# A change to a kernel

A Trainium2 kernel in raw Bass. Each change is traced through the code before it is run; then its result is given, and at the end why.

## The inputs

From the reference program:

~~~python
kernel_name = 'mk_conv_seq_d2_conv_nhwc512_r2_5fb94e'
~~~

The reference program's inputs, by name, type and shape:

~~~text
x: float32 [4, 32, 32, 256]
L0_conv_ln_g: float32 [256]
L0_conv_ln_b: float32 [256]
L0_conv_wq: float32 [256, 256]
L0_conv_bq: float32 [256]
L0_conv_wv: float32 [256, 256]
L0_conv_bv: float32 [256]
L0_conv_dw_w: float32 [256, 1, 7, 7]
L0_conv_dw_b: float32 [256]
L0_conv_pw_w: float32 [2, 256, 1, 1]
L0_conv_mq_w: float32 [256, 256]
L0_conv_mq_b: float32 [256]
L0_conv_mk_w: float32 [256, 256]
L0_conv_mk_b: float32 [256]
L0_conv_mv_w: float32 [256, 256]
L0_conv_mv_b: float32 [256]
L0_conv_mo_w: float32 [256, 256]
L0_conv_mo_b: float32 [256]
L0_conv_mlp_w: float32 [256, 256]
L0_conv_mlp_b: float32 [256]
L1_conv_w_theta: float32 [256, 32]
L1_conv_b_theta: float32 [32]
L1_conv_w_phi: float32 [256, 32]
L1_conv_b_phi: float32 [32]
L1_conv_w_g: float32 [256, 128]
L1_conv_b_g: float32 [128]
L1_conv_w_o: float32 [128, 256]
L1_conv_b_o: float32 [256]
L1_conv_sigma: float32 []
~~~

## The kernel

This version passes the check below. Parts that the changes do not touch are left out, as marked.

~~~python
from contextlib import ExitStack
import numpy as np
import concourse.bass as bass
from concourse import mybir
F32 = mybir.dt.float32
F32R = mybir.dt.float32r
I32 = mybir.dt.int32
ALU = mybir.AluOpType
ACT = mybir.ActivationFunctionType
AX = mybir.AxisListType
P = 128
B, H, W, C = 4, 32, 32, 256
HW = H * W
NT = HW // P
CB = C // P
R, KS = 2, 7
HG_, WG_ = H // R, W // R
S_ = HG_ * WG_
NH = 8
HD = C // NH
HQ = P // HD
NHG = NH // HQ
NJ = HW // C
# ... lines 24 to 27 left out
HALF = HW // 2
# ... lines 29 to 32 left out
K_ID = 0
# ... lines 34 to 48 left out
    def __init__(self, sem, per, unit=1):
        self.sem, self.per, self.unit = sem, per, unit
    def at(self, b, n):
        assert 1 <= n <= self.per
        return (b * self.per + n) * self.unit
# ... lines 54 to 56 left out
        self.empty, self.full, self.done = earlier, earlier + 1, earlier + 1
class Ring:
    def __init__(self, tiles, filled, drained, order):
        self.order = order
# ... lines 61 to 71 left out
    at = UNITS * b + s - back
# ... lines 73 to 80 left out
def in_front(b, s, stage):
    slots_of = FRONT_SLOTS_OF_1 if b == 0 else FRONT_SLOTS
    return b + 1 < B and slots_of.get(stage) == s
# ... lines 84 to 103 stand in the diff
            order += [("mlp", m, 0, jp) for jp in range(2)] * post
        if s == 2 and b:
            order += [("vh", b)] * cur
# ... lines 107 to 149 left out
    order = []
    for b, s in slots():
        for half in range(2):
# ... lines 153 to 158 left out
    order = []
# ... lines 160 to 167 left out
def build(nc, a, out):
# ... lines 169 to 172 left out
    with ctx:
        def sb(name, shape, dt=F32):
            return ctx.enter_context(nc.sbuf_tensor(name, shape, dt))
        def sem(name):
            return ctx.enter_context(nc.semaphore(name))
        consts = sb("consts", [P, K_M32])
        ident = consts[:, K_ID:K_ID + P]
        refs = consts[:, K_REF:K_REF + 4]
        wq = sb("wq", [P, CB, C])
# ... lines 182 to 184 left out
        mo = sb("mo", [P, CB, C])
        mlp = sb("mlp", [P, CB, C])
        w_tp = sb("w_tp", [P, CB, 4 * C8])
        w_g = sb("w_g", [P, CB, C2])
        w_o = sb("w_o", [P, C])
# ... lines 190 to 196 stand in the diff
        bq_c, bv_c = cols[:, 0, 0:2], cols[:, 0, 2:4]
        mqb_c, mkb_c = cols[:, 1, 4:6], cols[:, 1, 6:8]
# ... lines 199 to 202 left out
        bqh_c, bkh_c = cols[:, 0, 22:24], cols[:, 0, 24:26]
        conv_w = sb("conv_w", [P, 8, TAPS, TAPS, 32])
# ... lines 205 to 210 stand in the diff
        corners = sb("corners", [P, 2, 2, 2 * C])
        qpad = sb("qpad", [P, 4, PLANE, PLANE])
# ... lines 213 to 223 left out
        k_parts = cstack[:, 0].rearrange("p k r x -> p (k r x)")[:, 0:2 * NHG * S_].rearrange(
# ... lines 225 to 228 left out
        k_st = sb("k_st", [P, 2, HQ, NHG, S_], F32R)
        q_st = sb("q_st", [P, NH, HW], F32R)
        vh = sb("vh", [P, 2, C])
# ... lines 232 to 235 left out
        att = sb("att", [P, NHG, HW])
# ... lines 237 to 242 left out
        zt = sb("zt", [P, CB, HW])
        th_st = sb("th_st", [P, HW], F32R)
        ph_st = sb("ph_st", [P, S_], F32R)
# ... lines 246 to 256 left out
        m32 = tmp[:, 3328:3328 + 32]
        t_mq = zt[:, 0, 0:512].rearrange("p (t c) -> p t c", t=2)
# ... lines 259 to 264 stand in the diff
        qpad1 = att[:].rearrange("p g s -> p (g s)")[:, 0:4 * PLANE * PLANE].rearrange(
            "p (q r x) -> p q r x", q=4, r=PLANE)
        ps_s = ctx.enter_context(nc.psum_tensor("ps_s", [P, 4, S_], F32))
        ps_t = ctx.enter_context(nc.psum_tensor("ps_t", [P, 4, S_], F32))
# ... lines 269 to 277 left out
        def signal(name, per, unit=1):
            return Signal(sem(name), per, unit)
# ... lines 280 to 283 left out
        minus_rows = sem("minus_rows")
        P_EPS, P_ROWS, P_TAPS, P_QPAD, P_QPAD1, P_ONES, P_CONV, P_BV = 1, 2, 3, 4, 5, 6, 11, 13
        D_ORDERS, D_COLS, D_BIAS, D_ALL = 2, 3, 5, 6
# ... lines 287 to 294 stand in the diff
        ln1_dev = signal("ln1_dev", 1)
        ln1_scaled = signal("ln1_scaled", NT)
        xln_ready = signal("xln_ready", NT)
        conv_in = [signal(f"conv_in{cb}", 4, 16) for cb in range(CB)]
        conv_done = signal("conv_gelu", 1)
        pos_step = signal("pos_step", 5)
        row_done = signal("row_done", 2)
        ramp_step = signal("ramp_step", 6)
# ... lines 303 to 309 stand in the diff
        max_hi = signal("max_hi", UNITS)
        max_in = [signal(f"max_in{k}", UNITS, 16) for k in range(2)]
        den_log = signal("den_log", UNITS)
        rden_done = signal("rden_done", UNITS)
        ln2_stat = signal("ln2_stat", NT)
        ln2_aggr = signal("ln2_aggr", NT)
# ... lines 316 to 327 left out
        class Loads:
            def __init__(self, name):
                self.sem, self.pairs = sem(name), []
            def add(self, dst, src):
# ... lines 332 to 334 left out
            def add_to_all_rows(self, dst, src):
                self.add(dst, src.rearrange("(a c) -> a c", a=1).broadcast_to([P, C]))
            def start(self, eng):
                for dst, src in self.pairs:
                    eng.dma_start(dst, src).then_inc(self.sem, 16)
            def wait(self, eng):
                eng.wait_ge(self.sem, 16 * len(self.pairs))
        for_q, for_norm, for_image, for_conv, for_taps, for_fused, for_keys, for_rest = [
# ... lines 343 to 350 left out
        for at, name in ((0, "bq"), (2, "bv"), (4, "mq_b"), (6, "mk_b"), (8, "ln_g"), (10, "ln_b"), (12, "dw_b")):
# ... lines 352 to 363 left out
        for_keys.add_matrix(t_mk, a["L0_conv_mk_w"])
# ... lines 365 to 371 stand in the diff
            for_rest.add_matrix(w_tp[:, :, row * C8:(row + 1) * C8], a["L1_conv_w_theta"])
        for_rest.add_matrix(w_tp[:, :, 3 * C8:4 * C8], a["L1_conv_w_phi"])
        for_rest.add_matrix(w_g[:], a["L1_conv_w_g"])
        for_rest.add(w_o[:], a["L1_conv_w_o"])
# ... lines 376 to 396 left out
        def over_rows(row, n):
            return row[:].rearrange("p (a c) -> p a c", a=1).broadcast_to([P, n, C])
# ... lines 399 to 405 left out
        def _(sp):
            def load_a(b):
                if b:
                    sp.wait_ge(xln_ready.sem, xln_ready.at(b - 1, NT))
                rows = x_rows[b].rearrange("(t p) c -> p t c", p=P)
                for half in range(2):
                    sp.dma_start(xa[:, half * NJ:(half + 1) * NJ], rows[:, half * NJ:(half + 1) * NJ]
                                 ).then_inc(xa_in[half].sem, 16)
# ... lines 414 to 428 left out
            def behind_max_row(b, u):
                sp.wait_ge(max_in[u % 2].sem, max_in[u % 2].at(b, 2 * (u // 2) + 2))
            def stack_conv(b, cb):
                for jp in range(2):
                    k = dense.use("qimg", b, cb, jp)
                    sp.wait_ge(k.drained, k.done)
# ... lines 435 to 437 left out
                if b:
                    k = dense.use("conv", b - 1, cb)
                    sp.wait_ge(k.filled, k.full)
                    if cb == 0:
                        for hg in range(NHG):
                            sp.wait_ge(k_in[hg].sem, k_in[hg].at(b - 1, 3))
                stack_planes(sp, b, cb, range(4))
            def stack_q(b, half, groups=range(NHG)):
                for hg in groups:
                    k = dense.use("qh", b, half, hg)
                    sp.wait_ge(k.drained, k.done)
                if b:
                    k = t_ring.use("t", b - 1, 4 * half + 3, 1)
                    sp.wait_ge(k.filled, k.full)
                for hg in groups:
                    for row, part in enumerate((0, 1, 0)):
                        sp.dma_start(
                            q_st[32 * row:32 * row + 32, hg * HQ:(hg + 1) * HQ, half * HALF:(half + 1) * HALF].bitcast(F32),
                            q_parts_tile(b, half)[:, part, hg, :].bitcast(F32)).then_inc(q_in[half][hg].sem, 16)
            def stack_k(b):
                k = dense.use("kh", b)
# ... lines 459 to 465 stand in the diff
                                     k_parts[:, part, hg, :].bitcast(F32)).then_inc(k_in[hg].sem, 16)
            def store(b):
                rows = out_rows[b].rearrange("(k p j) c -> p k j c", k=2, j=NJ)
                for cb in range(2):
                    for jp in range(2):
                        k = dense.use("o", b, cb, jp)
                        sp.wait_ge(k.drained, k.done)
                    sp.dma_start(rows[:, cb], z[b % 2][:, cb]).then_inc(out_stored.sem, 16)
            def slot(b, s):
                n, mm = b + 1, b - 2
                cur, front, fin = b < B, n < B, 0 <= mm < B
# ... lines 477 to 484 left out
                if b == B - 1:
# ... lines 486 to 488 left out
                    if s == 3:
                        behind_max_row(b, 2)
                        sp.wait_ge(out_stored.sem, out_stored.at(b - 2, 2))
# ... lines 492 to 501 left out
                if in_front(b, s, "kh"):
                    stack_k(n)
            load_a(0)
# ... lines 505 to 520 stand in the diff
            store(B - 2)
            store(B - 1)
            sp.wait_ge(out_stored.sem, out_stored.at(B - 1, 2))
        @block.tensor
        def _(pe):
            def turn_weights(w, ps):
                for nt in range(2):
# ... lines 528 to 533 stand in the diff
                        ins = pe.matmul(ps[:, kt, :], wt[:, nt, kt * P:(kt + 1) * P], m[:, nt, :],
                                        start=nt == 0, stop=nt == 1)
# ... lines 536 to 542 left out
            def setup_queries():
                for_fused.wait(pe)
# ... lines 545 to 556 left out
            def setup_values():
                for_keys.wait(pe)
# ... lines 559 to 570 left out
                ins.then_inc(ring.use(*key).filled, 1)
# ... lines 572 to 579 stand in the diff
                    for jj in range(2):
                        for kt in range(2):
                            t = 4 * jp + 2 * jj + kt
                            ins = pe.matmul(ps[:, jj, :], xln_tile(b)[:, t, cb * P:(cb + 1) * P], wq[:, kt, :],
                                            start=kt == 0, stop=kt == 1)
                    close_bank(ins, dense, "qimg", b, cb, jp)
# ... lines 586 to 607 left out
            def queries(b, half, groups=range(NHG)):
                for hg in groups:
                    ps = open_bank(dense, "qh", b, half, hg)
                    for kt in range(2):
                        ins = pe.matmul(ps[:].rearrange("p a s -> p (a s)"), w_qh[:, kt, hg * P:(hg + 1) * P],
                                        xln_tile(b)[:, kt:NT:2, half * P:(half + 1) * P], start=kt == 0, stop=kt == 1)
                    close_bank(ins, dense, "qh", b, half, hg)
# ... lines 615 to 660 left out
            def values_mixed(b, u):
                hg, _ = unit_at(u)
# ... lines 663 to 677 left out
            def project(b, cb, jp):
                ps = open_bank(dense, "z", b, cb, jp)
                if jp == 0:
                    read_by(v_ring, "v", b, 4 * cb + 3)
# ... lines 682 to 689 stand in the diff
                    ps = open_bank(dense, "znt", b, cb, kt)
                    if kt == 0:
                        pe.wait_ge(zn_done.sem, zn_done.at(b, (cb + 1) * NJ))
                    for j in range(NJ):
# ... lines 694 to 777 left out
            def slot(b, s):
                n, m, mm = b + 1, b - 1, b - 2
                cur, post, fin = b < B, 0 <= m < B, 0 <= mm < B
# ... lines 781 to 794 left out
                if s == 0 and fin:
# ... lines 796 to 802 stand in the diff
                    mix1(mm, 1)
                if s == 0 and cur:
# ... lines 805 to 812 stand in the diff
                    value_rows(b)
# ... lines 814 to 855 left out
                if in_front(b, s, "kh"):
                    keys(n)
                if s == 6 and post:
                    scores1(m, 1)
# ... lines 860 to 871 stand in the diff
            setup_vectors()
# ... lines 873 to 879 left out
            queries(0, 0, [0])
# ... lines 881 to 890 stand in the diff
                values(m, UNITS - 3)
# ... lines 892 to 921 left out
                mix1(m, 0)
# ... lines 923 to 929 stand in the diff
        def await_bank(eng, ring, *key):
# ... lines 931 to 936 left out
        def _(act):
# ... lines 938 to 946 left out
            def row_deviation(b):
                with_exp()
                act.wait_ge(ln1_aggr.sem, ln1_aggr.at(b, NT))
                act.activation(rs1[:], mv1[:, :, 1], ACT.Ln, bias=eps[:]).then_inc(ln1_log.sem, 1)
                act.wait_ge(ln1_log.sem, ln1_log.at(b, 1))
                act.activation(rs1[:], rs1[:], ACT.Exp, scale=-0.5).then_inc(ln1_dev.sem, 1)
            def residual_deviation(b, cb):
                with_exp()
                rows = slice(cb * NJ, (cb + 1) * NJ)
                act.wait_ge(ln2_aggr.sem, ln2_aggr.at(b, (cb + 1) * NJ))
                act.activation(rs2[:, rows], mv2[:, rows, 1], ACT.Ln, bias=eps[:]).then_inc(ln2_log.sem, 1)
                act.wait_ge(ln2_log.sem, ln2_log.at(b, cb + 1))
                act.activation(rs2[:, rows], rs2[:, rows], ACT.Exp, scale=-0.5).then_inc(ln2_dev.sem, 1)
            def conv_gelu(b, cb):
                with_gelu()
                if cb == conv_halves(b)[0]:
                    k = dense.use("conv", b, cb)
                    act.wait_ge(k.drained, k.done)
                    act.activation(gel[:, cb, :], gel[:, cb, :], ACT.Gelu).then_inc(conv_done.sem, 1)
                else:
                    ps = await_bank(act, dense, "conv", b, cb)
                    drain(act.activation(gel[:, cb, :], ps[:, 0, :], ACT.Gelu, bias=dwb_c[:, cb:cb + 1]),
                          dense, "conv", b, cb)
            def offset_tanh(b):
                with_gelu()
                ps = await_bank(act, dense, "off", b)
                drain(act.activation(pos[:], ps[:, 0, 0:4], ACT.Tanh), dense, "off", b)
            def query_hi(b, half):
                if half and b:
                    last = [(q_in[0][hg], b) for hg in range(NHG)]
                elif b == 1:
                    last = [(q_in[0][hg], 0) for hg in range(NHG)]
                else:
                    last = [(q_in[1][hg], b - 1) for hg in range(NHG)] if b else []
                for hg in range(NHG):
                    if last:
                        parts, of = last[hg]
                        act.wait_ge(parts.sem, parts.at(of, 3))
                    ps = await_bank(act, dense, "qh", b, half, hg)
                    act.activation(q_parts_tile(b, half)[:, 0, hg, :], ps[:].rearrange("p a s -> p (a s)"),
                                   ACT.Identity, bias=bqh_c[:, hg:hg + 1]).then_inc(q_hi_done.sem, 1)
# ... lines 988 to 995 stand in the diff
                if n >= 2:
                    act.wait_ge(max_in[n % 2].sem, 32 * (n // 2))
                act.activation(mx_t[0:HQ, u % 2, :], ps[0:HQ, 0, :], ACT.Copy).then_inc(max_hi.sem, 1)
            def exps(b, u, pr):
# ... lines 1000 to 1003 left out
                drain(act.activation(prob[:, u % 2, 2 * pr:2 * pr + 2].rearrange("p h m s -> p (h m) s"), ps_t[:],
                                     ACT.Exp), t_ring, "t", b, u, pr)
            def denominators(b, u):
                with_exp()
                await_bank(act, v_ring, "v", b, u)
                if UNITS * b + u:
                    k = v_ring.use("v", *divmod(UNITS * b + u - 1, UNITS))
                    act.wait_ge(k.drained, k.done)
# ... lines 1012 to 1014 left out
            def norm_turned(b, cb):
                for kt in range(CB):
                    ps = await_bank(act, dense, "znt", b, cb, kt)
                    drain(act.activation(turned_tile(b)[:, kt, cb * HALF:(cb + 1) * HALF], ps[:].rearrange("p a s -> p (a s)"),
# ... lines 1019 to 1035 left out
            def phi_hi(b):
                act.wait_ge(ph_pooled.sem, ph_pooled.at(b, 2))
                for row in range(3):
                    act.activation(ph_st[row * C8:(row + 1) * C8], ph_pool, ACT.Identity,
                                   bias=bph_c[2 * C8:3 * C8]).then_inc(ph_step.sem, 1)
# ... lines 1041 to 1050 left out
            def exps1(b, lh):
                with_exp()
                ps = await_bank(act, ring_of_t1(b, lh), "t1", b, lh)
                drain(act.activation(turned_tile(b)[:, :, lh * HALF:(lh + 1) * HALF],
                                     ps[:].rearrange("p (m a) s -> p m (a s)", m=2), ACT.Exp),
                      ring_of_t1(b, lh), "t1", b, lh)
            def slot(b, s):
# ... lines 1058 to 1073 left out
                if s == 6 and post:
                    theta_hi(m, 1)
# ... lines 1076 to 1082 stand in the diff
                if unit_of(b, s, 3):
                    denominators(*unit_of(b, s, 3))
                if in_front(b, s, "qh1") and b == 0:
                    query_hi(n, 1)
# ... lines 1087 to 1137 left out
            def setup_queries():
                act.wait_ge(setup_pe, 1)
                setup_copy(t_wqt, ps_s[:, 0:2, :])
                for_fused.wait(act)
                heads_inside(t_mqp, t_mq)
            def setup_weights():
                act.wait_ge(setup_pe, 2)
                setup_copy(t_wvt, ps_s[:, 2:4, :])
                for_keys.wait(act)
                heads_inside(t_mkp, t_mk)
                act.wait_ge(setup_pe, 3)
                setup_copy(w_qh[:], ps_t[:, 0:2, :])
            def setup_values():
                act.wait_ge(setup_pe, 6)
# ... lines 1152 to 1159 stand in the diff
            row_deviation(0)
            setup_queries()
            for_keys.start(act)
            for cb in range(CB):
                for jp in range(2):
                    k = dense.use("qimg", 0, cb, jp)
                    act.wait_ge(k.drained, k.done)
# ... lines 1167 to 1169 left out
            conv_gelu(0, 0)
            conv_gelu(0, 1)
# ... lines 1172 to 1189 stand in the diff
                for_conv.wait(dve)
                setup_copy(vec_rows[:, 1, :].rearrange("r (d h) -> r d h", h=HQ),
# ... lines 1192 to 1197 left out
            def setup_bias():
                dve.wait_ge(setup_pe, 5)
                dve.wait_ge(setup_dve, D_COLS)
                dve.tensor_tensor(bqh_c, ps_v[:, 1, 0:2], mqb_c, ALU.add).then_inc(setup_dve, 1)
                dve.tensor_tensor(bkh_c, ps_v[:, 1, 2:4], mkb_c, ALU.add).then_inc(setup_dve, 1)
            def setup_values():
# ... lines 1204 to 1216 stand in the diff
                    if t % NJ == 0:
                        dve.wait_ge(xa_in[t // NJ].sem, xa_in[t // NJ].at(b, 1))
                    dve.bn_stats(st1[:, t, :], xa[:, t, :]).then_inc(ln1_stat.sem, 1)
                if NT - 1 not in tiles:
                    return
                dve.wait_ge(ln1_stat.sem, ln1_stat.at(b, NT))
                for t in range(NT):
                    dve.bn_aggr(mv1[:, t, :], st1[:, t, :]).then_inc(ln1_aggr.sem, 1)
            def row_scale(b, tiles):
                if 0 in tiles:
                    dve.wait_ge(ln1_aggr.sem, ln1_aggr.at(b, NT))
                for t in tiles:
                    dve.scalar_tensor_tensor(xa[:, t, :], xa[:, t, :], mv1[:, t, 0:1], lng_all[:], ALU.subtract,
                                             ALU.mult).then_inc(ln1_scaled.sem, 1)
            def row_shift(b, tiles):
                dve.wait_ge(ln1_dev.sem, ln1_dev.at(b, 1))
                if b >= 2 and 0 in tiles:
                    for hg in range(NHG):
                        await_bank(dve, dense, "qh", 0 if b == 2 else b - 1, 1, hg)
                for t in tiles:
                    dve.wait_ge(ln1_scaled.sem, ln1_scaled.at(b, t + 1))
                    dve.scalar_tensor_tensor(xln_tile(b)[:, t, :], xa[:, t, :], rs1[:, t:t + 1], lnb_all[:],
                                             ALU.mult, ALU.add).then_inc(xln_ready.sem, 1)
# ... lines 1240 to 1252 stand in the diff
                            qpad_tile(b, cb)[:, q::2, 8 * jp + 2:8 * jp + 10, 2:2 + W // 2],
                            ps[:].rearrange("p a (r q x u) -> p q u (a r) x", q=2, u=2, x=W // 2)[:, q],
                            bq_all[:].rearrange("p a (r q x u) -> p q u (a r) x", q=2, u=2, x=W // 2)[:, q], ALU.add)
                    drain(ins, dense, "qimg", b, cb, jp)
            def query_lo(b, half, groups=range(NHG)):
                for hg in groups:
                    ps = await_bank(dve, dense, "qh", b, half, hg)
                    dve.wait_ge(q_hi_done.sem, q_hi_done.at(b, 2 * half + hg + 1))
                    parts = q_parts_tile(b, half)
                    drain(dve.scalar_tensor_tensor(parts[:, 1, hg, :], ps[:].rearrange("p a s -> p (a s)"),
                                                   bqh_c[:, hg:hg + 1], parts[:, 0, hg, :].bitcast(F32),
                                                   ALU.add, ALU.subtract), dense, "qh", b, half, hg)
            def conv_out(b, cb):
                ps = await_bank(dve, dense, "conv", b, cb)
                drain(dve.tensor_scalar(gel[:, cb, :], ps[:, 0, :], dwb_c[:, cb:cb + 1], None, ALU.add),
                      dense, "conv", b, cb)
            def positions(b):
                k = dense.use("off", b)
                dve.wait_ge(k.drained, k.done)
                dve.scalar_tensor_tensor(pos[:], pos[:], POS_SCALE, refs, ALU.mult, ALU.add).then_inc(pos_step.sem, 1)
                dve.wait_ge(pos_step.sem, pos_step.at(b, 1))
                dve.tensor_scalar(base[:], pos[:], -0.5, 0.0, ALU.add, ALU.max).then_inc(pos_step.sem, 1)
                dve.wait_ge(pos_step.sem, pos_step.at(b, 2))
                dve.tensor_scalar(base[:], base[:], float(W - 2), ROUND, ALU.min, ALU.add).then_inc(pos_step.sem, 1)
# ... lines 1277 to 1285 left out
            def corner_weights(b):
                dve.tensor_tensor(ramps[:, 0, :], pos[:], base[:], ALU.subtract).then_inc(ramp_step.sem, 1)
                dve.scalar_tensor_tensor(ramps[:, 1, :], base[:], 1.0, pos[:], ALU.add, ALU.subtract
                                         ).then_inc(ramp_step.sem, 1)
                dve.wait_ge(ramp_step.sem, ramp_step.at(b, 2))
                flat = ramps[:].rearrange("p c k -> p (c k)")
                dve.tensor_scalar(falling[:], flat, -1.0, 1.0, ALU.mult, ALU.add).then_inc(ramp_step.sem, 1)
                dve.wait_ge(ramp_step.sem, ramp_step.at(b, 3))
                dve.scalar_tensor_tensor(falling[:], flat, 1.0, falling[:], ALU.add, ALU.min).then_inc(ramp_step.sem, 1)
                dve.wait_ge(ramp_step.sem, ramp_step.at(b, 4))
                dve.tensor_scalar(flat, falling[:], 0.0, None, ALU.max).then_inc(ramp_step.sem, 1)
                dve.wait_ge(ramp_step.sem, ramp_step.at(b, 5))
                by_axis = ramps[:].rearrange("p c (s o) -> p o c s", o=2)
                down = by_axis[:, 0].rearrange("p (c a) s -> p c a s", a=1).broadcast_to([P, 2, 2, 2])
                across = by_axis[:, 1].rearrange("p (a c) s -> p a c s", a=1).broadcast_to([P, 2, 2, 2])
                dve.tensor_tensor(corner_w[:], down, across, ALU.mult).then_inc(ramp_step.sem, 1)
            def sampled(b):
                for st in range(2):
                    dve.wait_ge(corners_in[st].sem, corners_in[st].at(b, 2))
                    if st == 0:
                        dve.wait_ge(ramp_step.sem, ramp_step.at(b, 6))
                    for n in range(4):
                        below, right = divmod(n, 2)
                        corner = corners[:, st, below, right * C:(right + 1) * C]
                        weight = corner_w[:, below, right, st:st + 1]
                        if n == 0:
                            ins = dve.tensor_scalar(samp[:, st, :], corner, weight, None, ALU.mult)
                        else:
                            dve.wait_ge(samp_step.sem, samp_step.at(b, 4 * st + n))
                            ins = dve.scalar_tensor_tensor(samp[:, st, :], corner, weight, samp[:, st, :], ALU.mult,
                                                           ALU.add)
# ... lines 1317 to 1326 stand in the diff
                drain(dve.tensor_tensor(vh[:], ps[:], over_rows(bvh_all, 2), ALU.add), dense, "vh", b)
# ... lines 1328 to 1337 left out
            def normalise(b, u):
                hg, c0 = unit_at(u)
                dve.wait_ge(rden_done.sem, rden_done.at(b, u + 1))
                if b == 0 and u == 0:
# ... lines 1342 to 1348 stand in the diff
                    drain(dve.tensor_tensor(part, ps[:], part, ALU.add), dense, "z", b, cb, jp)
                    k = dense.use("z", b, cb, jp)
                    dve.wait_ge(k.drained, k.done)
# ... lines 1352 to 1356 left out
                for n in range(first, last):
                    dve.bn_aggr(mv2[:, n, :], st2[:, n - first, :]).then_inc(ln2_aggr.sem, 1)
# ... lines 1359 to 1368 left out
            def outputs(b, cb, parts=range(2)):
                for jp in parts:
                    k = dense.use("mlp", b, cb, jp)
                    part = z[b % 2][:, cb, 2 * jp:2 * jp + 2, :]
                    dve.wait_ge(k.drained, k.done)
                    dve.tensor_tensor(part, part, norm_tile(b, cb)[:, 2 * jp:2 * jp + 2, :], ALU.add).then_inc(y_done.sem, 1)
# ... lines 1375 to 1379 left out
            def theta_phi(b, lh):
# ... lines 1381 to 1384 left out
                part = th_st[mid_rows, n].rearrange("p (j q) -> p j q", j=NJ)
# ... lines 1386 to 1390 left out
            def phi_lo(b):
                dve.wait_ge(ph_pooled.sem, ph_pooled.at(b, 2))
                dve.wait_ge(ph_step.sem, ph_step.at(b, 3))
                lo = ph_st[2 * C8:3 * C8]
# ... lines 1395 to 1407 left out
            def result_rows(b, cb, parts=range(2)):
                for jp in parts:
                    ps = await_bank(dve, dense, "o", b, cb, jp)
                    for jj in range(2):
                        j = 2 * jp + jj
                        n = cb * NJ + j
                        part = z[b % 2][:, cb, j, :]
# ... lines 1415 to 1419 left out
            def result_weights(b):
# ... lines 1421 to 1423 left out
                dve.wait_ge(k.drained, k.done)
# ... lines 1425 to 1428 left out
            def slot(b, s):
                n, m, mm = b + 1, b - 1, b - 2
                cur, front, post, fin = b < B, n < B, 0 <= m < B, 0 <= mm < B
                if unit_of(b, s, 1):
                    maxima_lo(*unit_of(b, s, 1))
                if in_front(b, s, "qh1") and b:
# ... lines 1435 to 1440 stand in the diff
                    row_shift(n, range(NJ, NT))
                if s == 2 and b == 0:
                    row_stats(n + 1)
                if s == 2 and in_front(b, 1, "qimg1"):
                    q_image(n, 1)
# ... lines 1446 to 1463 stand in the diff
                    residual(m, 1)
# ... lines 1465 to 1475 left out
                if in_front(b, s, "qh1") and b == 0:
                    query_lo(n, 1)
                if in_front(b, s, "conv0") and b == 0:
# ... lines 1479 to 1508 stand in the diff
            def tail(m):
# ... lines 1510 to 1535 left out
            for_norm.wait(dve)
# ... lines 1537 to 1539 left out
            for_image.wait(dve)
            dve.wait_ge(setup_pool, P_QPAD1)
            q_image(0, 0)
# ... lines 1543 to 1552 stand in the diff
            setup_bias()
# ... lines 1554 to 1575 stand in the diff
                    if part == 0:
                        pool.wait_ge(max_hi.sem, max_hi.at(b, u + 1))
                    else:
                        k = dense.use("mxt", b, u)
                        pool.wait_ge(k.drained, k.done)
                    pool.dma_start(q_st[96 + part:97 + part, hg * HQ:(hg + 1) * HQ, c0:c0 + S_].bitcast(F32),
                                   mx_t[32 * part:32 * part + HQ, u % 2, :].bitcast(F32)).then_inc(max_in[u % 2].sem, 16)
            def outputs(b, cb):
                for jp in range(2):
                    k = dense.use("mlp", b, cb, jp)
                    part = z[b % 2][:, cb, 2 * jp:2 * jp + 2, :]
                    pool.wait_ge(k.drained, k.done)
                    pool.tensor_tensor(part, part, norm_tile(b, cb)[:, 2 * jp:2 * jp + 2, :], ALU.add).then_inc(y_done.sem, 1)
            def sampled(b, st):
                pool.wait_ge(corners_in[st].sem, corners_in[st].at(b, 2))
                if st == 0:
                    pool.wait_ge(ramp_step.sem, ramp_step.at(b, 6))
                    k = dense.use("vh", b - 1)
                    pool.wait_ge(k.filled, k.full)
                for n in range(4):
                    below, right = divmod(n, 2)
                    corner = corners[:, st, below, right * C:(right + 1) * C]
                    weight = corner_w[:, below, right, st:st + 1]
                    pool.tensor_scalar(corner if n else samp[:, st, :], corner, weight, None, ALU.mult
                                       ).then_inc(weighted.sem if n else samp_step.sem, 1)
                for n in range(1, 4):
                    below, right = divmod(n, 2)
                    pool.wait_ge(weighted.sem, weighted.at(b - 1, 3 * st + n))
                    pool.wait_ge(samp_step.sem, samp_step.at(b, 4 * st + n))
                    pool.tensor_tensor(samp[:, st, :], samp[:, st, :], corners[:, st, below, right * C:(right + 1) * C],
                                       ALU.add).then_inc(samp_step.sem, 1)
            def max_row1(b):
                for part in range(2):
                    if part == 0:
                        pool.wait_ge(max1_hi.sem, max1_hi.at(b, 1))
                    else:
                        k = dense.use("mxt1", b)
                        pool.wait_ge(k.drained, k.done)
                    pool.dma_start(th_st[96 + part:97 + part, :].bitcast(F32),
                                   mx1_t[:, part, :].bitcast(F32)).then_inc(max1_in.sem, 16)
# ... lines 1616 to 1626 left out
            def slot(b, s):
# ... lines 1628 to 1630 left out
                if in_front(b, s, "off"):
# ... lines 1632 to 1639 stand in the diff
                    for st in range(2) if b else (s - 4,):
# ... lines 1641 to 1654 stand in the diff
                    pool.wait_ge(setup_pool, P_ONES + 2 * px + py)
# ... lines 1656 to 1658 left out
            pool.wait_ge(xln_ready.sem, xln_ready.at(0, NT))
# ... lines 1660 to 1666 left out
                    ALU.mult).then_inc(setup_pool, 1)
# ... lines 1668 to 1674 stand in the diff
            max_row1(B - 1)
# ... lines 1676 to 1697 left out
~~~

## The check

Each version is built for the chip and then run in the instruction-level simulator with its race detector on. The run must end, and the outputs must be finite and agree with the reference within bounds. A version can fail by a data race, a semaphore race, a deadlock, NaN or inf, wrong values, a read of memory that it has not written, or a refusal by the build. The simulator fills memory that was never written with NaN and refuses most reads of bytes that still belong to an earlier tile. The race detector takes semaphore waits and drains, with what follows from them, as order. Queue order serves between TensorE's matmuls and transposes, except in the row-tile case below; on another engine it does not order a compute instruction's write after an earlier compute instruction's read, whatever the distance. It also counts as data races, when nothing orders them, two engines on one PSUM bank and 32-partition quadrant, reads included; two matmuls from different row tiles of one tiling mode into one bank and quadrant; and two Pool instructions in which different Q7 cores both read or both write the same 16 partitions, the cores being counted from each operand's start partition. A wait on an engine's compute instruction covers its earlier compute instructions. Most reads of SBUF or PSUM bytes last written under another tensor's name are refused, padding included.

## Change 1, to the kernel above

~~~diff
--- before.py
+++ after.py
@@ -84,20 +84,21 @@
 def dense_order():
     order = [("qimg", 0, cb, jp) for cb in range(CB) for jp in range(2)]
     order += [("conv", 0, cb) for cb in range(CB)] + [("off", 0), ("qh", 0, 0, 0)]
-    order += [("qimg", 1, 1, jp) for jp in range(2)] + [("qh", 0, 0, 1)] + [("qh", 0, 1, hg) for hg in range(NHG)] + [("kh", 0)] + [("qimg", 1, 0, jp) for jp in range(2)]
+    order += [("qimg", 1, 1, jp) for jp in range(2)] + [("qh", 0, 0, 1), ("kh", 0)] + [("qh", 0, 1, hg) for hg in range(NHG)]
     for b, s in slots():
         n, m, mm = b + 1, b - 1, b - 2
         cur, post, fin = b < B, 0 <= m < B, 0 <= mm < B
         if unit_of(b, s, 1):
             order += [("mxt", *unit_of(b, s, 1))]
         if b == 0 and s == 0:
-            order += [("vh", b)]
+            order += [("vh", b)] + [("qimg", n, 0, jp) for jp in range(2)]
         if in_front(b, s, "off"):
             order += [("off", n)]
         if s == 0:
             order += ([("den", mm)] + [("o", mm, 0, jp) for jp in range(2)]) * fin
-            order += [("qimg", n, 0, jp) for jp in range(2)] * (in_front(b, s, "qimg0") and not fin)
+            order += [("qimg", n, 0, 0)] * (in_front(b, s, "qimg0") and not fin)
             order += [("znt", m, 0, kt) for kt in range(CB)] * post
+            order += [("qimg", n, 0, 1)] * (in_front(b, s, "qimg0") and not fin)
             order += [("o", mm, 1, jp) for jp in range(2)] * fin
             order += [("qimg", n, 0, jp) for jp in range(2)] * (in_front(b, s, "qimg0") and fin)
         if s == 1:
@@ -190,7 +191,6 @@
         bq_all = sb("bq_all", [P, 2, C])
         lng_all = sb("lng_all", [P, C])
         lnb_all = sb("lnb_all", [P, C])
-        mob_all = sb("mob_all", [P, C])
         bo_all = sb("bo_all", [P, C])
         bvh_all = sb("bvh_all", [P, C])
         cols = sb("cols", [P, 3, 32])
@@ -205,6 +205,7 @@
         ones = sb("ones", [P, 32])
         eps = sb("eps", [P, 1])
         mlpb_hl = sb("mlpb_hl", [P, C], F32R)
+        mob_hl = sb("mob_hl", [P, C], F32R)
         ones_r = sb("ones_r", [P, P], F32R)
         xa = sb("xa", [P, NT, C])
         xln = sb("xln", [P, NT, C])
@@ -259,6 +260,7 @@
         t_mk = zt[:, 0, 512:1024].rearrange("p (t c) -> p t c", t=2)
         mvb_all = zt[:, 1, 0:C]
         mlpb_all = rden1
+        mob_all = zt[:, 1, C + 3 * P:C + 3 * P + C]
         vec_rows = zt[0:N_ROWS, 1, C:C + 3 * P].rearrange("p (n c) -> p n c", n=3)
         taps = tmp[:, 3360:3360 + 8 * KS * KS].rearrange("p (k y x) -> p k y x", k=8, y=KS)
         taps_by_plane = tmp[:, 3752:3752 + 8 * TAPS * TAPS].rearrange("p (k y x) -> p k y x", k=8, y=TAPS)
@@ -287,8 +289,8 @@
         A_WQT, A_MQP, A_WVT, A_MKP, A_QUERY, A_KEY, A_ALL = 1, 2, 3, 4, 5, 6, 7
         xa_in = [signal(f"xa_in{half}", 1, 16) for half in range(2)]
         z_in = [signal(f"z_in{half}", 1, 16) for half in range(2)]
-        z_biased = signal("z_biased", 4)
         bias_rows_done = sem("bias_rows_done")
+        BIAS_EMPTY, BIAS_OF_MLP, BIAS_OF_OUTPUT = 3, 6, 9
         ln1_stat = signal("ln1_stat", NT)
         ln1_aggr = signal("ln1_aggr", NT)
         ln1_log = signal("ln1_log", 1)
@@ -303,7 +305,8 @@
         corners_in = [signal(f"corners_in{st}", 2, 16) for st in range(2)]
         samp_step = signal("samp_step", 8)
         weighted = signal("weighted", 6)
-        k_hi_done = signal("k_hi_done", 1)
+        k_hi_done = signal("k_hi_done", NHG)
+        k_lo_done = signal("k_lo_done", 1)
         k_in = [signal(f"k_in{hg}", 3, 16) for hg in range(NHG)]
         q_hi_done = signal("q_hi_done", 2 * NHG)
         q_in = [[signal(f"q_in{half}_{hg}", 3, 16) for hg in range(NHG)] for half in range(2)]
@@ -365,7 +368,7 @@
         for_keys.add_matrix(t_mv, a["L0_conv_mv_w"])
         for_keys.add_to_all_rows(mvb_all[:], a["L0_conv_mv_b"])
         for_rest.add_matrix(mo[:], a["L0_conv_mo_w"])
-        for_rest.add_to_all_rows(mob_all[:], a["L0_conv_mo_b"])
+        for_rest.add_to_all_rows(mob_all, a["L0_conv_mo_b"])
         for_rest.add_matrix(mlp[:], a["L0_conv_mlp_w"])
         for_image.add_to_all_rows(mlpb_all, a["L0_conv_mlp_b"])
         for row in range(3):
@@ -459,7 +462,9 @@
                 for hg in range(NHG):
                     for row, part in enumerate((0, 0, 1)):
                         if part == 0:
-                            sp.wait_ge(k_hi_done.sem, k_hi_done.at(b, 1))
+                            sp.wait_ge(k_hi_done.sem, k_hi_done.at(b, hg + 1))
+                        elif hg == 0:
+                            sp.wait_ge(k_lo_done.sem, k_lo_done.at(b, 1))
                         else:
                             sp.wait_ge(k.drained, k.done)
                         sp.dma_start(k_st[32 * row:32 * row + 32, b % 2, :, hg, :].bitcast(F32),
@@ -505,16 +510,18 @@
             for_image.start(sp)
             sp.wait_ge(setup_pool, P_ROWS)
             for_conv.start(sp)
-            for_rest.start(sp)
-            load_a(1)
             stack_conv(0, 0)
             stack_conv(0, 1)
+            load_a(1)
+            for_rest.start(sp)
             stack_q(0, 0, [0])
             stack_conv(1, 1)
             stack_k(0)
             stack_q(0, 0, [1])
             stack_conv(1, 0)
+            behind_max_row(0, 0)
             load_a(2)
+            behind_max_row(0, 1)
             stack_q(0, 1)
             for b, s in slots():
                 slot(b, s)
@@ -528,6 +535,11 @@
                     for kt in range(2):
                         ins = pe.transpose(ps[:, nt, kt * P:(kt + 1) * P], w[:, kt, nt * P:(nt + 1) * P], ident)
                 ins.then_inc(setup_pe, 1)
+            def keep_clock():
+                for _ in range(4):
+                    for nt in range(2):
+                        for kt in range(2):
+                            pe.transpose(ps_t[:, nt, kt * P:(kt + 1) * P], wq[:, kt, nt * P:(nt + 1) * P], ident)
             def multiply_weights(wt, m, ps):
                 for kt in range(2):
                     for nt in range(2):
@@ -572,8 +584,8 @@
             def read_by(ring, *key):
                 k = ring.use(*key)
                 pe.wait_ge(k.drained, k.done)
-            def q_image(b, cb):
-                for jp in range(2):
+            def q_image(b, cb, parts=range(2)):
+                for jp in parts:
                     ps = open_bank(dense, "qimg", b, cb, jp)
                     if cb == conv_halves(b)[0]:
                         pe.wait_ge(xln_ready.sem, xln_ready.at(b, (jp + 1) * NJ))
@@ -682,8 +694,9 @@
                 for jj in range(2):
                     j = 2 * jp + jj
                     for hg in range(NHG):
-                        ins = pe.matmul(ps[:, jj, :], att[:, hg, cb * HALF + j * P:cb * HALF + (j + 1) * P],
-                                        mo[:, hg, :], start=hg == 0, stop=hg == 1)
+                        pe.matmul(ps[:, jj, :], att[:, hg, cb * HALF + j * P:cb * HALF + (j + 1) * P],
+                                  mo[:, hg, :], start=hg == 0, stop=False)
+                    ins = pe.matmul(ps[:, jj, :], ones_r[:], mob_hl[:], start=False, stop=True)
                 close_bank(ins, dense, "z", b, cb, jp)
             def turn_rows(b, cb):
                 for kt in range(CB):
@@ -796,7 +809,7 @@
                     sums1(mm)
                     mix1(mm, 0)
                 if in_front(b, s, "qimg0") and not fin:
-                    q_image(n, 0)
+                    q_image(n, 0, [0])
                 if s == 0 and post:
                     turn_rows(m, 0)
                 if s == 0 and fin:
@@ -805,8 +818,9 @@
                     scores(b, s, 0)
                 if s == 0 and b == 0:
                     value_rows(b)
-                if in_front(b, s, "qimg0") and fin:
                     q_image(n, 0)
+                if in_front(b, s, "qimg0"):
+                    q_image(n, 0, range(2) if fin else [1])
                 if s == 1 and post:
                     mlp_rows(m, 0)
                 if s == 2 and cur and b:
@@ -860,12 +874,14 @@
                 if s == 7:
                     if b == 0:
                         for_rest.wait(pe)
+                        pe.wait_ge(bias_rows_done, BIAS_OF_OUTPUT)
                     for lh in range(2):
                         project(b, 0, lh)
                         if post:
                             shifted1(m, lh)
             for_q.wait(pe)
             turn_weights(wq, ps_s[:, 0:2, :])
+            keep_clock()
             q_image(0, 0)
             q_image(0, 1)
             setup_queries()
@@ -881,10 +897,9 @@
             q_image(1, 1)
             queries(0, 0, [1])
             setup_values()
-            queries(0, 1)
             pe.wait_ge(setup_act, A_ALL)
             keys(0)
-            q_image(1, 0)
+            queries(0, 1)
             def tail(m):
                 max_rows(m, UNITS - 1)
                 shifted(m, UNITS - 2, 0)
@@ -923,7 +938,7 @@
                 mix1(m, 1)
             pe.wait_ge(setup_dve, D_ALL)
             pe.wait_ge(minus_rows, 2)
-            pe.wait_ge(bias_rows_done, 5)
+            pe.wait_ge(bias_rows_done, BIAS_OF_MLP)
             for b, s in slots():
                 slot(b, s)
             tail(B - 1)
@@ -988,8 +1003,8 @@
             def key_hi(b):
                 ps = await_bank(act, dense, "kh", b)
                 for hg in range(NHG):
-                    ins = act.activation(k_parts[:, 0, hg, :], ps[:, hg, :], ACT.Identity, bias=bkh_c[:, hg:hg + 1])
-                ins.then_inc(k_hi_done.sem, 1)
+                    act.activation(k_parts[:, 0, hg, :], ps[:, hg, :], ACT.Identity, bias=bkh_c[:, hg:hg + 1]
+                                   ).then_inc(k_hi_done.sem, 1)
             def max_out(b, u):
                 ps = await_bank(act, dense, "mxt", b, u)
                 n = UNITS * b + u
@@ -1076,7 +1091,7 @@
                     phi_hi(m)
                 if s == 7 and post:
                     max_out1(m)
-                if s == 5 and n + 1 < B:
+                if s == (5 if b else 4) and n + 1 < B:
                     row_deviation(n + 1)
                 if unit_of(b, s, 2):
                     exps(*unit_of(b, s, 2), 1)
@@ -1152,8 +1167,8 @@
                 setup_copy(w_kh[:], ps_t[:, 2:4, :])
                 act.wait_ge(setup_pe, 7)
                 setup_copy(w_vh[:], ps_s[:, 0:2, :])
+            for_norm.start(act)
             for_q.start(act)
-            for_norm.start(act)
             for_taps.start(act)
             for_fused.start(act)
             act.wait_ge(setup_pool, P_EPS)
@@ -1172,18 +1187,14 @@
             offset_tanh(0)
             act.wait_ge(setup_dve, D_BIAS)
             query_hi(0, 0)
-            query_hi(0, 1)
             setup_values()
             key_hi(0)
+            query_hi(0, 1)
             for b, s in slots():
                 slot(b, s)
             tail(B - 1)
         @block.vector
         def _(dve):
-            dve.memset(k_st[96:98].bitcast(F32), -1.0).then_inc(minus_rows, 1)
-            dve.memset(ph_st[96:98, :].bitcast(F32), -1.0).then_inc(minus_rows, 1)
-            dve.memset(ones_r[:].bitcast(F32), 1.0).then_inc(bias_rows_done, 1)
-            dve.memset(mlpb_hl[:].bitcast(F32), 0.0).then_inc(bias_rows_done, 1)
             def setup_copy(dst, src):
                 dve.tensor_copy(dst, src).then_inc(setup_dve, 1)
             def setup_orders():
@@ -1204,13 +1215,13 @@
                 dve.wait_ge(setup_pe, 8)
                 for_keys.wait(dve)
                 dve.tensor_tensor(bvh_all[:], ps_s[:, 2, :], mvb_all[:], ALU.add).then_inc(setup_dve, 1)
-            def bias_row_parts():
-                dve.wait_ge(bias_rows_done, 2)
+            def bias_row_parts(parts, bias, done):
+                dve.wait_ge(bias_rows_done, done)
                 lo = 32
-                dve.tensor_copy(mlpb_hl[0:1], mlpb_all[0:1]).then_inc(bias_rows_done, 1)
-                dve.tensor_copy(mlpb_hl[lo:lo + 1], mlpb_all[lo:lo + 1]).then_inc(bias_rows_done, 1)
-                dve.wait_ge(bias_rows_done, 4)
-                dve.tensor_tensor(mlpb_hl[lo:lo + 1], mlpb_all[lo:lo + 1], mlpb_hl[lo:lo + 1].bitcast(F32),
+                dve.tensor_copy(parts[0:1], bias[0:1]).then_inc(bias_rows_done, 1)
+                dve.tensor_copy(parts[lo:lo + 1], bias[lo:lo + 1]).then_inc(bias_rows_done, 1)
+                dve.wait_ge(bias_rows_done, done + 2)
+                dve.tensor_tensor(parts[lo:lo + 1], bias[lo:lo + 1], parts[lo:lo + 1].bitcast(F32),
                                   ALU.subtract).then_inc(bias_rows_done, 1)
             def row_stats(b, tiles=range(NT)):
                 for t in tiles:
@@ -1240,13 +1251,13 @@
             def row_norm(b, tiles):
                 row_scale(b, tiles)
                 row_shift(b, tiles)
-            def q_image(b, cb):
+            def q_image(b, cb, parts=range(2)):
                 if b >= 2 and cb:
                     dve.wait_ge(conv_in[0].sem, conv_in[0].at(b, 4))
                 elif b:
                     k = 1 if b > 2 else 0
                     dve.wait_ge(conv_in[cb or k].sem, conv_in[cb or k].at(b - 1, 4))
-                for jp in range(2):
+                for jp in parts:
                     ps = await_bank(dve, dense, "qimg", b, cb, jp)
                     for q in range(2):
                         ins = dve.tensor_tensor(
@@ -1317,10 +1328,12 @@
                         ins.then_inc(samp_step.sem, 1)
             def key_lo(b):
                 ps = await_bank(dve, dense, "kh", b)
-                dve.wait_ge(k_hi_done.sem, k_hi_done.at(b, 1))
+                dve.wait_ge(k_hi_done.sem, k_hi_done.at(b, NHG))
                 for hg in range(NHG):
                     ins = dve.scalar_tensor_tensor(k_parts[:, 1, hg, :], ps[:, hg, :], bkh_c[:, hg:hg + 1],
                                                    k_parts[:, 0, hg, :].bitcast(F32), ALU.add, ALU.subtract)
+                    if hg == 0:
+                        ins.then_inc(k_lo_done.sem, 1)
                 drain(ins, dense, "kh", b)
             def value_rows(b):
                 ps = await_bank(dve, dense, "vh", b)
@@ -1342,7 +1355,7 @@
                     dve.wait_ge(conv_in[1].sem, conv_in[1].at(1, 4))
                 drain(dve.tensor_tensor(att[:, hg, c0:c0 + S_], ps_v[:, 0, :], rden[:], ALU.mult), v_ring, "v", b, u)
             def residual(b, cb):
-                dve.wait_ge(z_biased.sem, z_biased.at(b, 2 * cb + 2))
+                dve.wait_ge(z_in[cb].sem, z_in[cb].at(b, 1))
                 for jp in range(2):
                     ps = await_bank(dve, dense, "z", b, cb, jp)
                     part = z[b % 2][:, cb, 2 * jp:2 * jp + 2, :]
@@ -1435,6 +1448,8 @@
                     query_lo(n, 1)
                 if s and cur:
                     maxima(b, s, 0)
+                if s and in_front(b, s - 1, "off"):
+                    corner_weights(n)
                 if s == 0 and post:
                     residual_norm(m, 0)
                 if in_front(b, s, "qimg0") and b > 1:
@@ -1446,18 +1461,20 @@
                 if in_front(b, s, "off"):
                     positions(n)
                 if s == 4 and b and n + 1 < B:
-                    row_stats(n + 1)
+                    row_scale(n + 1, range(NT))
                 if s == 0 and fin:
                     result(mm)
                     result_rows(mm, 1)
                 if in_front(b, s, "qimg0") and not fin:
-                    q_image(n, 0)
+                    q_image(n, 0, [0])
                 if s == 0 and cur:
                     maxima(b, s, 0)
-                if in_front(b, s, "qimg0") and fin:
-                    q_image(n, 0)
+                if in_front(b, s, "qimg0"):
+                    q_image(n, 0, range(2) if fin else [1])
                 if s == (2 if b else 0) and cur:
                     value_rows(b)
+                if s == 0 and b == 0:
+                    q_image(n, 0)
                 if in_front(b, s, "conv0") and b:
                     conv_out(n, conv_halves(n)[0])
                 if s == 3 and post:
@@ -1479,30 +1496,31 @@
                     conv_out(n, conv_halves(n)[0])
                 if s == 2 and b == 0:
                     row_scale(n + 1, range(NT))
+                if s == 6 and b == 0:
+                    row_shift(n + 1, range(NJ))
+                    for_rest.wait(dve)
+                    bias_row_parts(mob_hl, mob_all, BIAS_OF_MLP)
                 if s == 6 and post:
                     maxima1(m, 0)
                 if s == 3 and post:
                     theta_phi(m, 0)
+                    if n + 1 < B:
+                        dve.wait_ge(ln2_aggr.sem, ln2_aggr.at(m, NT))
+                        row_stats(n + 1)
                     g_rows(m, 0)
                 if in_front(b, s, "qh0"):
                     query_lo(n, 0)
                 if s == 3 and post:
                     residual_norm(m, 1)
-                if in_front(b, s, "off"):
-                    corner_weights(n)
-                if s == 4 and b and n + 1 < B:
-                    row_scale(n + 1, range(NT))
                 if s == 6 and post:
                     g_rows(m, 1)
                 if in_front(b, s, "kh"):
                     key_lo(n)
                 if s == 6 and post:
                     maxima1(m, 1)
-                if b == 0 and s in (5, 7):
-                    row_shift(n + 1, range(NJ) if s == 5 else range(NJ, NT))
+                if b == 0 and s == 7:
+                    row_shift(n + 1, range(NJ, NT))
                 if s == 7 and cur:
-                    if b == 0:
-                        for_rest.wait(dve)
                     residual(b, 0)
                 if s == 7 and b and n + 1 < B:
                     row_shift(n + 1, range(NJ))
@@ -1543,10 +1561,10 @@
             q_image(0, 1)
             row_stats(1)
             setup_columns()
-            bias_row_parts()
+            bias_row_parts(mlpb_hl, mlpb_all, BIAS_EMPTY)
             row_scale(1, range(NT))
+            conv_out(0, 0)
             row_shift(1, range(NT))
-            conv_out(0, 0)
             for_q.wait(dve)
             positions(0)
             corner_weights(0)
@@ -1554,22 +1572,16 @@
             dve.wait_ge(setup_dve, D_BIAS)
             query_lo(0, 0, [0])
             q_image(1, 1)
+            sampled(0)
             query_lo(0, 0, [1])
-            sampled(0)
-            query_lo(0, 1)
             key_lo(0)
             setup_values()
-            q_image(1, 0)
+            query_lo(0, 1)
             for b, s in slots():
                 slot(b, s)
             tail(B - 1)
         @block.gpsimd
         def _(pool):
-            def bias_rows(b, half):
-                pool.wait_ge(z_in[half].sem, z_in[half].at(b, 1))
-                for jp in range(2):
-                    part = z[b % 2][:, half, 2 * jp:2 * jp + 2, :]
-                    pool.tensor_tensor(part, part, over_rows(mob_all, 2), ALU.add).then_inc(z_biased.sem, 1)
             def max_row(b, u):
                 hg, c0 = unit_at(u)
                 for part in range(2):
@@ -1632,8 +1644,6 @@
                     gather(n)
                 if s == 1 and 0 <= m < B:
                     outputs(m, 0)
-                if s == (4 if 0 < b < B - 1 else 5 if b else 6):
-                    bias_rows(b, 0)
                 if s == 4 and 0 <= m < B:
                     outputs(m, 1)
                 if s in ((5,) if b else (4, 5)) and n < B:
@@ -1641,14 +1651,19 @@
                         sampled(n, st)
                 if s == 7 and 0 <= m < B:
                     max_row1(m)
-                if s == (6 if b else 7):
-                    bias_rows(b, 1)
             pool.memset(eps[:], EPS).then_inc(setup_pool, 1)
             pool.memset(vec_rows[:], 0.0).then_inc(setup_pool, 1)
             pool.memset(taps_by_plane, 0.0).then_inc(setup_pool, 1)
             pool.memset(qpad[:], 0.0).then_inc(setup_pool, 1)
             pool.memset(qpad1, 0.0).then_inc(setup_pool, 1)
             pool.memset(ones[:], 1.0).then_inc(setup_pool, 1)
+            pool.memset(ones_r[:].bitcast(F32), 1.0).then_inc(bias_rows_done, 1)
+            pool.memset(mlpb_hl[:].bitcast(F32), 0.0).then_inc(bias_rows_done, 1)
+            pool.memset(mob_hl[:].bitcast(F32), 0.0).then_inc(bias_rows_done, 1)
+            pool.wait_ge(bias_rows_done, BIAS_EMPTY)
+            pool.memset(ph_st[96:98, :].bitcast(F32), -1.0).then_inc(minus_rows, 1)
+            pool.wait_ge(minus_rows, 1)
+            pool.memset(k_st[96:98].bitcast(F32), -1.0).then_inc(minus_rows, 1)
             for_taps.wait(pool)
             for px in range(2):
                 for py in range(2):
@@ -1668,7 +1683,6 @@
             pool.wait_ge(setup_dve, D_COLS)
             pool.tensor_copy(t_bv, bv_c.rearrange("p (t a) -> p t a", a=1).broadcast_to([P, 2, P])).then_inc(setup_pool, 1)
             gather(0)
-            for_rest.wait(pool)
             for b, s in slots():
                 slot(b, s)
             max_row(B - 1, UNITS - 1)
~~~

### Trace

1. The diff, in order.
- dense_order: kh(0) moves ahead of qh(0,1,*). qimg(1,0) moves behind vh(0). For b=1, qimg(2,0) splits around znt.
- mob_all leaves its own tensor for zt[:,1,640:896], and mob_hl (F32R, 1 KiB) is added.
- z_biased goes. BIAS_EMPTY/OF_MLP/OF_OUTPUT = 3/6/9 arrive. k_hi_done becomes per hg, and k_lo_done is new.
- SP: stack_k waits, order of for_rest and load_a, and two behind_max_row.
- PE: keep_clock, split q_image, bias matmul in project, new setup order.
- ACT: per-hg key_hi, row_deviation(2) at slot 4, for_norm first, query_hi(0,1) after key_hi.
- DVE: memsets removed, bias_row_parts generalised, residual waits z_in, corner_weights one slot later, row_stats/row_scale/row_shift moved.
- Pool: bias_rows removed; memsets of ones_r, mlpb_hl, mob_hl, ph_st[96:98], k_st[96:98] added.

2. Does the dense order match the PE and its drainers? Setup order is qimg(0), conv(0), off, qh(0,0,0), qimg(1,1), qh(0,0,1), kh(0), qh(0,1,0..1). The PE issues `queries(0, 0, [0])`, `q_image(1, 1)`, `queries(0, 0, [1])`, `keys(0)`, `queries(0, 1)`: equal. At b=0, s=0 both sides give vh, qimg(1,0,0), qimg(1,0,1), since `value_rows(b)` is followed by `q_image(n, 0)`. At b=1 the order is qimg(2,0,0), znt 0 and 1, qimg(2,0,1), and the PE does q_image [0], turn_rows, scores, q_image [1]. DVE takes [0], maxima, [1]. With fin, both parts come after o(mm,1). These close.

3. Can SP lock up? `stack_conv(1, 0)` waits for qimg(1,0), now drained in DVE slot 0. Slot 0 needs k_st and q_st of hg 0, half 0, issued earlier by `stack_k(0)` and `stack_q(0, 0, [0])`. `behind_max_row(0, 0)` waits max_in[0] ≥ 32 and `behind_max_row(0, 1)` waits max_in[1] ≥ 32. Those rows come at slots 1 and 2. Project reads unit 4*cb+3 for half cb, so half 1 is first needed at unit 4. DVE's `row_stats(n + 1)` at slot 2, b=0 needs load_a(2), which sits behind unit 0 only. No cycle is visible.

4. bias_rows_done: three Pool memsets give 3. `bias_row_parts(mlpb_hl, mlpb_all, BIAS_EMPTY)` waits 3, copies to 5, waits 5, ends at 6. The mob call waits 6, reaches 8, waits 8, ends at 9. PE waits 6 before the slots and 9 before the first project. No later increment can arrive before the earlier wait is met, as DVE starts only at 3. Closed.

5. mob_all in zt: mvb_all is 0:256, vec_rows 256:640, mob_all 640:896 of 1024. DVE runs `for_rest.wait(dve)` before reading it, under the zt tensor. Aliases in the left-out lines around 246 to 256 cannot be checked. mob_hl has zeros from Pool, hi in row 0, lo in row 32. ones_r times it adds hi+lo to every row, within the open group (`stop=False`, then `stop=True`). Net SBUF growth is zero.

6. Keys: key_hi increments k_hi_done twice; stack_k waits hg+1. For part 1, hg 0 waits k_lo_done, whose increment sits on DVE's hg 0 write; hg 1 waits the drain. key_lo waits k_hi_done at NHG, so ACT and DVE do not meet in the bank. Closed.

7. residual waits `z_in[cb].at(b, 1)`, so the DMA into z has landed, and no Pool add remains. The removed for_rest wait on Pool served mob_all, which Pool no longer reads. row_stats(n+1) at slot 3 waits ln2_aggr(m, NT), produced by residual(m, 1) printed ahead of it. Where SP issues that load in slot is left out. corner_weights(n) follows positions(n) by a slot, and Pool's sampled waits ramp_step 6.

8. keep_clock writes ps_t[:,0:2] from the PE only; setup writes to ps_t follow on the same queue. TensorE order serves, since matmuls start and complete in program order as the Trainium skill says.

9. Pool memsets: five previously full or partition-0 starts, now two starting at partition 96. By the check, cores are counted from the operand's start, so `pool.memset(k_st[96:98]...)` has core 0 writing in partitions 96-111. A full 128-partition operand has core 6 writing there. Is each neighbour ordered? Before: `pool.wait_ge(bias_rows_done, BIAS_EMPTY)` waits on mob_hl's memset and covers all earlier ones. Between ph_st and k_st: `pool.wait_ge(minus_rows, 1)`, same core anyway.

10. After: what waits on minus_rows 2 within Pool? The next lines are `for_taps.wait(pool)`, a DMA count started by ACT, which depends on nothing of k_st. Then comes `pool.wait_ge(setup_pool, P_ONES + 2 * px + py)`. At px=py=0 this is setup_pool ≥ 6, met by the `ones` memset, which is before the k_st memset. So the first tap instruction may start on core 6 while core 0 still fills partitions 96-97 of k_st. The Trainium skill's GPSIMD page states that consecutive Pool instructions are no barrier between the Q7 cores. The only wait on minus_rows 2 is `pe.wait_ge(minus_rows, 2)`.

11. Does a later wait mend this? The second trip waits setup_pool ≥ 7, and a wait on the first tap instruction covers k_st's memset. So exactly one pair is open: the k_st memset and the first tap instruction. Its body is in left-out lines 1656 to 1658. The views `taps_by_plane = tmp[:, ...]` and `taps = tmp[:, ...]` span all partitions, and taps_by_plane is cleared over all of them. A start at 0 with 128 partitions is what they suggest. The bytes differ from k_st's, but the rule as given names the 16 partitions, reads against reads included, not the bytes.

12. Weighing: ring orders, counts, the bias path and SP order close on the printed lines. The one open place is the k_st memset against the first tap instruction on Pool: different Q7 cores writing partitions 96-111 with no wait between. It arises from the queue itself, on every schedule, in setup. What remains uncertain is the unseen tap operand and whether disjoint bytes are exempt. The forecast is a data race reported there.

Verdict before the run: it fails with a data race (chance of passing: 40 in 100).

### Result

The version passed the check. It also gave the right result on a Trainium2 chip.

## Why change 1 passed

A near version failed with a data race:

~~~text
PsumBankConflict: PSUM bank conflict (core 0): DVE READ(ps_d2) and the earlier Activation READ(ps_d2) both use PSUM bank 7, partitions 0-31, and nothing orders them: the earlier instruction is Activation instruction #36 and engine DVE is only synchronized with Activation instructions through #35.
Prior Instruction I-3322 : ACT Activation out=[dt.float32r@cstack_set+256:[[2888, 128], [1, 256]]] in=[dt.float32@ps_d2_set+256:[[512, 128], [1, 256]], dt.float32@cols_set+25:[[96, 128], [1, 1]], 1, 0] func=ActivationFunctionType.Identity  update:S[k_hi_done]++1
[cut]
~~~

From that version to this one:

~~~diff
--- before.py
+++ after.py
@@ -1329,6 +1329,6 @@
             def key_lo(b):
                 ps = await_bank(dve, dense, "kh", b)
+                dve.wait_ge(k_hi_done.sem, k_hi_done.at(b, NHG))
                 for hg in range(NHG):
-                    dve.wait_ge(k_hi_done.sem, k_hi_done.at(b, hg + 1))
                     ins = dve.scalar_tensor_tensor(k_parts[:, 1, hg, :], ps[:, hg, :], bkh_c[:, hg:hg + 1],
                                                    k_parts[:, 0, hg, :].bitcast(F32), ALU.add, ALU.subtract)
@@ -1506,4 +1506,5 @@
                     theta_phi(m, 0)
                     if n + 1 < B:
+                        dve.wait_ge(ln2_aggr.sem, ln2_aggr.at(m, NT))
                         row_stats(n + 1)
                     g_rows(m, 0)
~~~

The place most easily broken is the dense bank that holds `kh`. `key_hi` now increments `k_hi_done` after each of its two activations, and both read that bank; `key_lo` reads it too, on DVE. The passing line is `dve.wait_ge(k_hi_done.sem, k_hi_done.at(b, NHG))` before the loop, with NHG = 2, so DVE starts only after both ACT reads.

In the near version the wait stood inside the loop as `k_hi_done.at(b, hg + 1)`. DVE could then read for hg 0 after the first increment. The message names that state: the earlier read is Activation #36, which reads `ps_d2` at +256 with the bias at `cols` +25, the second group, while DVE is synchronized only through #35. Both reads use PSUM bank 7, partitions 0-31.

The deciding rule is in the message and in the PSUM page of the Trainium skill: two engines may not use one bank and quadrant at once, reads against reads included. Different columns do not help. The kernel before the change kept this order with one increment after the last activation and `k_hi_done.at(b, 1)`. SP's per-group `hg + 1` wait is harmless, because SP's DMA reads `k_parts` in SBUF, not PSUM.

The trace in hindsight. Step 6 read the decisive wait correctly and closed the real risk. Steps 11 and 12 went wrong, and the core 6 in step 10 rests on the same guess. Step 11 took the first tap instruction to start at partition 0 over 128 partitions because the views "suggest" it, and step 12 turned that into a race "on every schedule". Only the two views of `tmp`, the memset of `taps_by_plane` and the wait `P_ONES + 2 * px + py` are printed, which fix neither the operand's start partition nor its span. The wait value 6 was counted correctly and does not cover the `k_st` memset; but step 12 itself left two points open, the operand and the disjoint bytes, so the printed lines supported a possible pair, not a certain one. The run reported no such pair; what explains that is not shown, since the tap instruction's lines are left out.

Step 9 also miscounted: six Pool memsets stood there before the change, and three full ones plus the two starting at partition 96 are added. Step 7 left the SP side of `z_in` unchecked and still moved on.

To carry over. When a producer's single completion count is split per group, check that any other engine reading the same PSUM bank and quadrant still waits for the last group that uses it, or is otherwise ordered against that group's access, even if it needs only the first group's columns.
